# A change to a kernel

A Trainium2 kernel in raw Bass. Each change is traced through the code before it is run; then its result is given, and at the end why.

## The inputs

From the reference program:

~~~python
kernel_name = 'mk_gnn_preln_d4_gnn_r32_d9e126'
~~~

The reference program's inputs, by name, type and shape:

~~~text
x: float32 [3125, 16]
src: int32 [100000]
dst: int32 [100000]
edge_attr_16: float32 [100000, 16]
edge_type_8: int32 [100000]
edge_weight: float32 [100000]
L0_gnn_edge_emb: float32 [8, 256]
L0_gnn_w_ih: float32 [48, 16]
L0_gnn_w_hh: float32 [48, 16]
L0_gnn_b_ih: float32 [48]
L0_gnn_b_hh: float32 [48]
L1_gnn_W_msg: float32 [16, 256]
L1_gnn_b_msg: float32 [256]
L1_gnn_W_attn: float32 [16, 256]
L1_gnn_b_attn: float32 [256]
L2_gnn_w0: float32 [16, 128]
L2_gnn_b0: float32 [128]
L2_gnn_w1: float32 [128, 128]
L2_gnn_b1: float32 [128]
L2_gnn_w2: float32 [128, 128]
L2_gnn_b2: float32 [128]
L2_gnn_w3: float32 [128, 16]
L2_gnn_b3: float32 [16]
L3_gnn_W1: float32 [64, 32]
L3_gnn_b1: float32 [64]
L3_gnn_W2: float32 [16, 64]
L3_gnn_b2: float32 [16]
~~~

## The kernel

This version passes the check below. Parts that the changes do not touch are left out, as marked.

~~~python
from contextlib import ExitStack
import concourse.bass as bass
from concourse import mybir
ALU = mybir.AluOpType
ACT = mybir.ActivationFunctionType
AX = mybir.AxisListType
F32 = mybir.dt.float32
I32 = mybir.dt.int32
BF16 = mybir.dt.bfloat16
FP16 = mybir.dt.float16
P = 128
N, E, D = 3125, 100000, 16
NB = -(-N // P)
NP = NB * P
TAIL = N - (NB - 1) * P
EP, EC = P, 784
MAIN, REST = E // P, E % P
NX = NB + 1
NS = 8
SC = EC // NS
TB = 8
NT = -(-2 * ((E + NB * (2 * P - 1)) // (2 * P)) // (2 * TB)) * 2 * TB
SLOTS = NT * P
IT = NT // (2 * TB)
ONE, FIELDS, REC = 16, 17, 24
WGT, SRC, TIX, LO, SRCC, KEY, LOE, NF = range(8)
# ... lines 27 to 31 left out
KP = len(PARTS) * K17
BT = 8
# ... lines 34 to 39 left out
AHEAD = 4
class Net:
    pass
def makers(nc, ctx, stage):
    def sb(name, shape, dt=F32):
        return ctx.enter_context(nc.sbuf_tensor(f"{stage}_{name}", shape, dt))
    def ps(name, shape, dt=F32):
        return ctx.enter_context(nc.psum_tensor(f"{stage}_{name}", shape, dt))
    def sem(name):
        made = nc.alloc_semaphore(f"{stage}_{name}")
        ctx.callback(PAST.append, made)
        return made
    return sb, ps, sem
# ... lines 53 to 60 left out
        sb, ps, sem = makers(nc, ctx, "rec")
        dst_i, src_i, typ_i, tmp_i = (sb(n, [EP, EC], I32) for n in ("dst_i", "src_i", "typ_i", "tmp_i"))
# ... lines 63 to 76 left out
        block = ctx.enter_context(nc.Block())
# ... lines 78 to 179 left out
        sb, ps, sem = makers(nc, ctx, "hist")
        hot_lo = sb("hot_lo", [EP, 2, NS // 2, P, 2], BF16)
        hot_hi = sb("hot_hi", [EP, 2, NS // 2, NX, 2], BF16)
# ... lines 183 to 189 left out
        counted, step, mm = sem("counted"), sem("step"), sem("mm")
        block = ctx.enter_context(nc.Block())
# ... lines 192 to 261 left out
        sb, ps, sem = makers(nc, ctx, "rank")
        pair = lambda n: [sem(n + "0"), sem(n + "1")]
        key_row, hi_row = sb("key_row", [EP, 2, NS, EP]), sb("hi_row", [NX, 2, NS, EP])
        hot_lo = sb("hot_lo", [EP, 2, NS // 2, P, 2], BF16)
        hot_hi = sb("hot_hi", [EP, 2, NS // 2, NX, 2], BF16)
# ... lines 267 to 274 left out
        hots, looked, counted = pair("hots"), pair("looked"), pair("counted")
        state, at_row, rec_in, sent = pair("state"), pair("at_row"), pair("rec_in"), pair("sent")
        chain, seeded, loads = sem("chain"), sem("seeded"), sem("loads")
# ... lines 278 to 281 left out
        block = ctx.enter_context(nc.Block())
        @block.sync
        def _(sp):
            with sp.Fori(0, turns) as i:
                for h in range(2):
                    sp.wait_ge(row_used[h], i + 1)
                    sp.dma_start(key_row[:, h], key_rows[bass.ds(2 * i + h, 1)].to_broadcast([EP, NS, EP])).then_inc(row_in[h], 16)
                    sp.dma_start(hi_row[:, h], hi_rows[bass.ds(2 * i + h, 1)].to_broadcast([NX, NS, EP])).then_inc(row_in[h], 16)
# ... lines 290 to 385 left out
        sb, ps, sem = makers(nc, ctx, "wts")
        zeroed, loaded, marks, step, all_in, spread = sem("zeroed"), sem("loaded"), sem("marks"), sem("step"), sem("all_in"), sem("spread")
        w_all, w_part = sb("w_all", [K17, 512]), sb("w_part", [K17, 3, 512], BF16)
        chan, row_i, row_f = sb("chan", [3 * D, 256]), sb("row_i", [3 * D, 1], I32), sb("row_f", [3 * D, 1])
        block = ctx.enter_context(nc.Block())
# ... lines 391 to 410 left out
        def _(pool):
            pool.iota(chan[:, :], pattern=[[1, D], [0, D]], base=0, channel_multiplier=0,
                      allow_small_or_imprecise_dtypes=True).then_inc(marks, 1)
            pool.iota(row_i[:, :], pattern=[[0, 1]], base=0, channel_multiplier=1).then_inc(marks, 1)
# ... lines 415 to 454 left out
        sb, ps, sem = makers(nc, ctx, "bt")
        iota, past = sb("iota", [NB, NT2]), sb("past", [NB, 2, NT2], BF16)
# ... lines 457 to 460 left out
        iota_s, mark_s, past_s, used, step, saved, row_in, ended = map(sem, names)
        block = ctx.enter_context(nc.Block())
        @block.gpsimd
        def _(pool):
            pool.iota(iota[:, :], pattern=[[1, NT2]], base=0, channel_multiplier=0,
                      allow_small_or_imprecise_dtypes=True).then_inc(iota_s, 1)
        @block.sync
        def _(sp):
            with nc.allow_non_contiguous_dma(reason="the ends of 625 buckets, turned"):
                sp.dma_start(m.ends_dram.rearrange("(s b) -> b s", b=NB), m.ends[:, :]).then_inc(saved, 16)
            sp.wait_ge(saved, 16)
            sp.dma_start(row[:, :], m.ends_dram[None, :]).then_inc(row_in, 16)
# ... lines 473 to 511 left out
    total = NT2 // BT
    with ExitStack() as ctx:
        sb, ps, sem = makers(nc, ctx, "adj")
        rec, fld = sb("rec", [P, NT2, 2]), sb("fld", [P, 5, NT2], BF16)
        rest = sb("rest", [P, NT2])
        iota, zeros = sb("iota", [P, P, 2], BF16), sb("zeros", [P, 512])
        now = sb("now", [P, 2, 5, BT], BF16)
        hot, near = sb("hot", [P, 2, BT // 2, P, 2], BF16), sb("near", [P, 2, BT // 2, P, 2], BF16)
        heavy = sb("heavy", [P, 2, 3, BT // 2, P, 2], BF16)
        whole = sb("whole", [P, GROUPS, 512])
        sums = ps("sums", [P, 8 * 512])
        names = ("rec_in", "step", "now_s", "near_s", "hot_s", "done", "evac", "copied", "cleared", "ready")
        rec_in, step, now_s, near_s, hot_s, done, evac, copied, cleared, ready = map(sem, names)
        saved = [sem(f"saved{k}") for k in range(GROUPS)]
        block = ctx.enter_context(nc.Block())
# ... lines 527 to 558 left out
            def spread(h, k):
                return now[:, h, k, :].rearrange("q (a t) -> q a t", t=2)[:, :, None, :].to_broadcast(wide)
# ... lines 561 to 573 left out
        def _(pool):
            with pool.Fori(0, total) as n:
                count = pool.value_load(m.table[0:1, bass.ds(n, 1), BT:BT + 1].rearrange("o n t -> o (n t)"), min_val=1, max_val=8 * NB)
                pool.wait_ge(evac, count)
                pool.sem_inc(ready, 1)
# ... lines 579 to 616 left out
        sb, ps, sem = makers(nc, ctx, stage)
        mean, var, sq, eps = sb("mean", [P, NB]), sb("var", [P, NB]), sb("sq", [P, NB, D]), sb("eps", [P, 1])
        step, var_s, root_s = sem("step"), sem("var_s"), sem("root_s")
        block = ctx.enter_context(nc.Block())
        wide = [P, NB, D]
# ... lines 622 to 640 left out
        def _(act):
            act.wait_ge(var_s, 2)
            nc.scalar.activation(var[:, :], var[:, :], ACT.Sqrt, bias=eps[:, 0:1], scale=1.0 / D).then_inc(root_s, 1)
def type_table(nc, m):
    with ExitStack() as ctx:
        sb, ps, sem = makers(nc, ctx, "typ")
        turned = ps("turned", [D, NP])
        turned_s, rows_s, one = sem("turned_s"), sem("rows_s"), sem("one")
        block = ctx.enter_context(nc.Block())
        @block.tensor
        def _(pe):
            for b in range(NB):
                last = nc.tensor.transpose(turned[:, b * P:(b + 1) * P], m.h[:, b, :], m.ident[:, :])
            last.then_inc(turned_s, 1)
        @block.scalar
        def _(act):
            act.wait_ge(one, 1)
            act.wait_ge(turned_s, 1)
            nc.scalar.copy(m.ht[0:D, :], turned[:, :]).then_inc(rows_s, 1)
        @block.vector
        def _(dve):
            nc.vector.memset(m.ht[:, :], 1.0).then_inc(one, 1)
    with ExitStack() as ctx:
        sb, ps, sem = makers(nc, ctx, "tab")
        table, prod = ps("table", [P, NP]), sb("prod", [P, NP])
        made, out_s, saved = sem("made"), sem("out_s"), sem("saved")
        block = ctx.enter_context(nc.Block())
        @block.tensor
        def _(pe):
            for b in range(NB):
                last = nc.tensor.matmul(table[:, b * P:(b + 1) * P], m.ht[0:D, b * P:(b + 1) * P], m.emb[:, :], start=True,
                                        stop=True, skip_group_check=True)
            last.then_inc(made, 1)
        @block.scalar
        def _(act):
            act.wait_ge(made, 1)
            nc.scalar.copy(prod[:, :], table[:, :]).then_inc(out_s, 1)
        @block.sync
        def _(sp):
            sp.wait_ge(out_s, 1)
            sp.dma_start(m.typed.rearrange("(b q t) d -> q b (t d)", q=P, t=8),
                         prod[:, :].rearrange("q (b c) -> q b c", b=NB)).then_inc(saved, 16)
            sp.wait_ge(saved, 16)
# ... lines 684 to 686 left out
    _, values = nc.values_load_multi_w_load_instructions(m.pair[0:1, bass.ds(pair, n)], engines=[engine], min_val=0, max_val=NB - 1,
                                                         skip_runtime_bounds_check_because=COUNTED)
# ... lines 689 to 693 left out
        last = nc.tensor.matmul(ap[:, c:c + w], m.zero_row[0:1, 0:rows], m.zero_row[0:1, 0:w], start=True, stop=True,
                                skip_group_check=True)
    return last
def middle(nc, m):
    part, groups, DEEP = NT // 8, NT // TB, 24
    turns, wide = NT // 32, 32 * NB
    with ExitStack() as ctx:
        sb, ps, sem = makers(nc, ctx, "mid")
        idx, ring = sb("idx", [P, NT], I32), sb("ring", [P, DEEP, TB, 2 * D])
        rec, split3 = sb("rec", [P, 2, TB, REC]), sb("split3", [P, 2, TB, KP], BF16)
        rest, out = sb("rest", [P, TB, K17]), sb("out", [KP, 2, TB * P], BF16)
        hot_d, hot_s = sb("hot_d", [P, 2, TB, P]), sb("hot_s", [P, 2, TB // 2, P, 2], BF16)
        iota = sb("iota", [P, P, 2], BF16)
        src_i, hi_i, lo_i = (sb(n, [P, NT], I32) for n in ("src_i", "hi_i", "lo_i"))
        real, hi, hot, lo = sb("real", [P, NT]), sb("hi", [P, NT]), sb("hot", [P, NT, NB], BF16), sb("lo", [P, NT], BF16)
# ... lines 709 to 711 left out
        row_n, run, first, off = (sb(n, [NB, NB]) for n in ("row_n", "run", "first", "off"))
# ... lines 713 to 717 left out
        tally, small, shared, sums = ps("tally", [part, 512]), ps("small", [NB, 512]), ps("shared", [P, 512]), ps("sums", [P, 512])
# ... lines 719 to 729 left out
        gathered = [sem(f"gathered{k}") for k in range(4)]
        with ExitStack() as phase:
            load_sb, _, _ = makers(nc, phase, "midl")
            parts = load_sb("parts", [P, 2, part // 2, REC])
# ... lines 734 to 738 left out
        block = ctx.enter_context(nc.Block())
# ... lines 740 to 742 left out
        slot = m.fields
# ... lines 744 to 822 left out
            def link(ins):
                c[0] = c[0] + 1
                ins.then_inc(chain, 1)
                dve.wait_ge(chain, c[0])
# ... lines 827 to 1005 left out
        sb, ps, sem = makers(nc, ctx, "gru")
# ... lines 1007 to 1009 left out
        block = ctx.enter_context(nc.Block())
        @block.tensor
        def _(pe):
            for b in range(NB):
                last = nc.tensor.transpose(turned[:, b * P:(b + 1) * P], m.sums[:, b, 0:D], m.ident[:, :])
            last.then_inc(turned_s, 1)
        @block.vector
        def _(dve):
            nc.vector.memset(mt[:, :], 1.0).then_inc(one, 1)
            dve.wait_ge(one, 1)
            dve.wait_ge(turned_s, 1)
            nc.vector.tensor_copy(mt[0:D, :], turned[:, :]).then_inc(one, 1)
    with ExitStack() as ctx:
        sb, ps, sem = makers(nc, ctx, "gat")
# ... lines 1024 to 1026 left out
        made, act_s, step = sem("made"), sem("act_s"), sem("step")
        block = ctx.enter_context(nc.Block())
# ... lines 1029 to 1069 left out
HB = 4
W40 = D + 3 * D // 2
HT = NT // HB
class Turn:
    def __init__(self, i, p, period):
        self.i, self.p, self.period = i, p, period
        self.n = i * period + p
    def mod(self, k):
        return self.p % k
    def div(self, k):
        return self.i * (self.period // k) + self.p // k
    def plus(self, d):
        return Turn(self.i, self.p + d, self.period)
# ... lines 1083 to 1100 left out
def inside(n, total=HT):
    return not isinstance(n, int) or 0 <= n < total
def wait(eng, sem, value):
    if not isinstance(value, int) or value > 0:
        eng.wait_ge(sem, value)
# ... lines 1106 to 1108 left out
def gather(pool, table, idx, ring, idx_s, gathered, freed, tiles, turns):
# ... lines 1110 to 1117 left out
def attention_rows(nc, m):
    with ExitStack() as ctx:
        sb, ps, sem = makers(nc, ctx, "ar")
        row, rest = sb("row", [P, NB, W40]), sb("rest", [P, NB, D])
        step, saved = sem("step"), sem("saved")
        parts = row[:, :, :].bitcast(BF16)[:, :, 2 * D:2 * W40]
        block = ctx.enter_context(nc.Block())
        @block.vector
        def _(dve):
            nc.vector.tensor_copy(row[:, :, 0:D], m.h[:, :, :])
            split(nc, dve, step, m.h[:, :, :], rest[:, :, :], [parts[:, :, k * D:(k + 1) * D] for k in range(3)])
        @block.sync
        def _(sp):
            sp.wait_ge(step, 4)
            sp.dma_start(m.node40.rearrange("(b q) d -> q b d", q=P), row[:, :, :]).then_inc(saved, 16)
            sp.wait_ge(saved, 16)
# ... lines 1134 to 1141 left out
def segment_max(nc, m):
    with ExitStack() as ctx:
        sb, ps, sem = makers(nc, ctx, "mx")
        idx, ring = sb("idx", [P, NT], I32), sb("ring", [P, AHEAD, HB, W40])
        src_t, src_w = sb("src_t", [3 * D, 2, 512], BF16), sb("src_w", [P, 2, 512])
        feat, far, hot = sb("feat", [KP, 2, 512], BF16), sb("far", [P, 2, 512]), sb("hot", [P, 2, HB, P])
        logit, run, run_e = sb("logit", [P, 2, 512]), sb("run", [P, 2, 2, 512]), sb("run_e", [P, 2, HB, 256])
        src_ps, wide, net = ps("src_ps", [3 * D, 512], BF16), ps("wide", [P, 2, 512]), ps("net", [P, 2, 512])
        back, best = [ps("back0", [P, 2, 256]), ps("back1", [P, 2, 256])], ps("best", [P, 2, 256])
        gathered, loaded = [sem(f"gathered{k}") for k in range(AHEAD)], [sem("loaded0"), sem("loaded1")]
# ... lines 1152 to 1155 left out
        block = ctx.enter_context(nc.Block())
# ... lines 1157 to 1168 left out
        def _(pool):
            gather(pool, m.node40, idx, ring, idx_s, gathered, held, HB, HT)
        @block.vector
        def _(dve):
# ... lines 1173 to 1179 left out
            def turn(q, h):
# ... lines 1181 to 1200 left out
        def _(act):
            def sources(r):
                act.wait_ge(src_s, r.n + 1)
                nc.scalar.copy(src_t[:, r.mod(2)], src_ps[:, :]).then_inc(src_t_s, 1)
                nc.scalar.copy(m.held[:, bass.ds(r.n * HB, HB), :], ring[:, r.mod(AHEAD), :, 0:D]).then_inc(held, 1)
# ... lines 1206 to 1209 left out
            def turn(r):
# ... lines 1211 to 1221 left out
        def _(pe):
            def sources(r):
                slot = r.mod(AHEAD)
# ... lines 1225 to 1242 left out
            def turn(r):
# ... lines 1244 to 1269 left out
        sb, ps, sem = makers(nc, ctx, "spt")
        step = sem("step")
        block = ctx.enter_context(nc.Block())
# ... lines 1273 to 1281 left out
def soft_sums(nc, m):
    turns, sets = NT // 2, 3
    period, last_ones = 12, (NT // 2) % 12
    with ExitStack() as ctx:
        sb, ps, sem = makers(nc, ctx, "sm")
        feat, low = sb("feat", [KP, 2, 512], BF16), sb("low", [P, 2, 512], FP16)
        hot_t, hot = sb("hot_t", [P, 2, 512], BF16), sb("hot", [P, 2, HB, P])
        both = sb("both", [P, 2, 2, 2, 256])
# ... lines 1290 to 1292 left out
        sums = [ps(f"sums{k}", [P, 512]) for k in range(2)]
# ... lines 1294 to 1298 left out
        block = ctx.enter_context(nc.Block())
# ... lines 1300 to 1317 left out
        def _(pool):
            pool.wait_ge(order_in, 32)
            for t in range(NT):
                pool.indirect_dma_start(m.slots2, bass.IndirectOffsetOnAxis(ap=row2[:, t:t + 1], axis=0),
                                        rec2[:, t, :], None).then_inc(m.ordered, 16)
        @block.vector
        def _(dve):
# ... lines 1325 to 1332 left out
            def enter(r):
                k = r.mod(sets)
                wide = [P, 2, 2 * D, D]
# ... lines 1336 to 1345 left out
            def add(r):
# ... lines 1347 to 1350 left out
                wait(dve, kept, r.n)
                nc.vector.tensor_tensor(row, row, sums[r.mod(2)][:, :], ALU.add).then_inc(kept, 1)
            def turn(r):
# ... lines 1354 to 1373 left out
        def _(act):
            def turn(r):
                act.wait_ge(tops_s, r.n + 1)
                wait(act, sums_s, r.n - 1)
                nc.scalar.activation(both[:, r.mod(2), :, 0, :], net_a[r.mod(sets)][:, :, :], ACT.Exp).then_inc(exp_s, 1)
            rounds(act, turns, period, last_ones, turn)
        @block.tensor
        def _(pe):
            values = []
            def network(r):
                k, h = r.mod(sets), r.mod(4) // 2
                if r.mod(2) == 0:
                    pe.wait_ge(loaded[h], (r.div(4) + 1) * 32)
                wait(pe, both_s, r.n - sets + 1)
# ... lines 1388 to 1393 left out
            def top(r, b):
                k, h = r.mod(sets), r.mod(4) // 2
                if r.mod(2) == 0:
                    pe.wait_ge(hot_t_s, r.div(2) + 1)
# ... lines 1398 to 1405 left out
            def spread(r):
                h = r.mod(4) // 2
                if r.mod(2) == 0:
                    pe.wait_ge(hot_s, r.div(2) + 1)
                pe.wait_ge(both_s, r.n + 1)
                wait(pe, kept, r.n - 1)
# ... lines 1412 to 1415 left out
            def turn(r):
# ... lines 1417 to 1425 left out
            first = blocks_of(nc, m, mybir.EngineType.PE, 0, 2)
# ... lines 1427 to 1433 left out
def attend(nc, m):
    with ExitStack() as ctx:
        sb, ps, sem = makers(nc, ctx, "att")
        half = NB // 2 + 1
        none, total = sb("none", [P, half, 256]), sb("total", [P, NB, D])
        step = sem("step")
        block = ctx.enter_context(nc.Block())
        @block.gpsimd
        def _(pool):
            pool.wait_ge(m.ordered, 16 * NT)
        @block.vector
        def _(dve):
            c = [0]
            def link(ins):
                c[0] = c[0] + 1
                ins.then_inc(step, 1)
                dve.wait_ge(step, c[0])
            for b in (slice(0, half), slice(half, NB)):
                den, num = m.acc[:, b, 0:256], m.acc[:, b, 256:512]
                now = none[:, 0:b.stop - b.start, :]
# ... lines 1454 to 1458 left out
            nc.vector.tensor_tensor(m.x[:, :, :], m.x[:, :, :], total[:, :, :], ALU.add).then_inc(step, 1)
def convolve(nc, m, stage, layer, width):
    with ExitStack() as ctx:
        sb, ps, sem = makers(nc, ctx, stage)
        sums = ps("sums", [width, NP])
        made, done = sem("made"), sem("done")
        block = ctx.enter_context(nc.Block())
        @block.sync
        def _(sp):
            for s in range(RING, NB):
                load_strip(nc, m, sp, NB * layer + s)
        @block.vector
        def _(dve):
            dve.wait_ge(made, 1)
            nc.vector.tensor_tensor(m.agg[0:width, :], sums[:, :], m.dinv_row[0:width, :], ALU.mult).then_inc(done, 1)
        @block.tensor
        def _(pe):
            for b in range(NB):
                nc.tensor.matmul(sums[:, b * P:(b + 1) * P], m.g[:, b, 0:width], m.twice[:, :], start=b % 4 == 0, stop=False,
                                 skip_group_check=True)
# ... lines 1479 to 1488 left out
def dense(nc, m, stage, k):
    with ExitStack() as ctx:
        sb, ps, sem = makers(nc, ctx, stage)
        out = ps("out", [P, NP])
        made, done = sem("made"), sem("done")
        block = ctx.enter_context(nc.Block())
        @block.tensor
        def _(pe):
            for c in range(0, NP, 512):
                w = min(512, NP - c)
                last = nc.tensor.matmul(out[:, c:c + w], m.conv_w[k][:, :], m.agg[0:D, c:c + w], start=True, stop=True)
            last.then_inc(made, 1)
        @block.scalar
        def _(act):
            act.wait_ge(made, 1)
            nc.scalar.activation(m.hidden[:, :], out[:, :], ACT.Relu, bias=m.conv_b[k][:, 0:1]).then_inc(done, 1)
def project(nc, m, stage, k, width, activate):
    with ExitStack() as ctx:
        sb, ps, sem = makers(nc, ctx, stage)
        out = ps("out", [P, NB, width])
        made, scaled, ready = sem("made"), sem("scaled"), sem("ready")
        block = ctx.enter_context(nc.Block())
        @block.scalar
        def _(act):
            if activate:
                nc.scalar.activation(m.hidden[:, :], m.agg[:, :], ACT.Relu, bias=m.conv_b[k - 1][:, 0:1]).then_inc(ready, 1)
        @block.tensor
        def _(pe):
            if activate:
                pe.wait_ge(ready, 1)
            for b in range(NB):
                last = nc.tensor.matmul(out[:, b, :], m.hidden[:, b * P:(b + 1) * P], m.conv_w[k][:, :], start=True, stop=True,
                                        skip_group_check=True)
            last.then_inc(made, 1)
        @block.vector
        def _(dve):
            dve.wait_ge(made, 1)
            nc.vector.tensor_tensor(m.g[:, :, 0:width], out[:, :, :], m.dinv[:, :, None].to_broadcast([P, NB, width]),
                                    ALU.mult).then_inc(scaled, 1)
        @block.sync
        def _(sp):
            for s in range(RING):
                load_strip(nc, m, sp, NB * k + s)
def close_convolutions(nc, m):
    with ExitStack() as ctx:
        sb, ps, sem = makers(nc, ctx, "clo")
        out = ps("out", [P, 512])
        ready, made, done = sem("ready"), sem("made"), sem("done")
        block = ctx.enter_context(nc.Block())
        @block.scalar
        def _(act):
            nc.scalar.activation(m.hidden[0:D, :], m.agg[0:D, :], ACT.Identity, bias=m.conv_b[3][:, 0:1]).then_inc(ready, 1)
        @block.tensor
        def _(pe):
            pe.wait_ge(ready, 1)
            for b in range(NB):
                last = nc.tensor.transpose(out[:, b * D:(b + 1) * D], m.hidden[0:D, b * P:(b + 1) * P], m.ident[0:D, 0:D])
            last.then_inc(made, 1)
        @block.vector
        def _(dve):
            dve.wait_ge(made, 1)
            nc.vector.tensor_tensor(m.x[:, :, :], m.x[:, :, :], out[:, 0:NB * D].rearrange("q (b d) -> q b d", d=D),
                                    ALU.add).then_inc(done, 1)
def node_factors(nc, m):
    with ExitStack() as ctx:
        sb, ps, sem = makers(nc, ctx, "nf")
        saved, loaded, scaled = sem("saved"), sem("loaded"), sem("scaled")
        block = ctx.enter_context(nc.Block())
        @block.vector
        def _(dve):
            nc.vector.tensor_scalar(m.twice[:, :], m.ident[:, :], 2.0, None, ALU.mult).then_inc(scaled, 1)
            nc.vector.tensor_tensor(m.g[:, :, 0:D], m.h[:, :, :], m.dinv[:, :, None].to_broadcast([P, NB, D]), ALU.mult).then_inc(scaled, 1)
# ... lines 1561 to 1570 left out
HW = D + 4
def sheaf_rows(nc, m):
    with ExitStack() as ctx:
        sb, ps, sem = makers(nc, ctx, "shr")
        wide, rest = sb("wide", [P, NB, HW]), sb("rest", [P, NB, HW])
        filled, step, saved = sem("filled"), sem("step"), sem("saved")
        block = ctx.enter_context(nc.Block())
        @block.vector
        def _(dve):
            nc.vector.memset(wide[:, :, :], 0.0).then_inc(filled, 1)
            dve.wait_ge(filled, 1)
            nc.vector.tensor_copy(wide[:, :, 0:D], m.h[:, :, :]).then_inc(filled, 1)
            nc.vector.tensor_copy(wide[:, :, D], m.dis[:, :]).then_inc(filled, 1)
            dve.wait_ge(filled, 3)
            split(nc, dve, step, wide[:, :, :], rest[:, :, :], [m.wide3[:, :, k, :] for k in range(3)])
        @block.sync
        def _(sp):
            sp.wait_ge(filled, 3)
            sp.dma_start(m.node20.rearrange("(b q) d -> q b d", q=P), wide[:, :, :]).then_inc(saved, 16)
            sp.wait_ge(saved, 16)
def sheaf_messages(nc, m):
    total = NT // TB
# ... lines 1593 to 1617 stand in the diff
            def load(q, h):
                n = 2 * q + h
                wait(sp, hot_t_s, n - 1)
                sp.dma_start(low[:, h], low_rows[bass.ds(n, 1)].to_broadcast([P, TB * P])).then_inc(loaded[h], 16)
            batches(sp, total, 3, 1, load)
        @block.vector
        def _(dve):
            def far_hots(r):
                n, q, h = r.n, r.div(2), r.mod(2)
# ... lines 1627 to 1647 stand in the diff
                def link(ins):
                    c[0] = c[0] + 1
                    ins.then_inc(chain, 1)
# ... lines 1651 to 1666 stand in the diff
                    link(nc.vector.tensor_reduce(dot[:, :, :], sq[:, :, :, :], AX.X, ALU.add))
                    link(nc.vector.scalar_tensor_tensor(msg[:, :, :, :].rearrange("q t a d -> q (t a) d"),
# ... lines 1669 to 1700 stand in the diff
                act.wait_ge(et_s, n + 1)
                nc.scalar.copy(ends_t[:, :], et_ps[:, :]).then_inc(ends_t_s, 1)
                for half in range(2):
# ... lines 1704 to 1727 stand in the diff
                        for part in range(3):
                            last = nc.tensor.matmul(xd[:, j, :], hot_t[:, j * P:(j + 1) * P],
                                                    m.wide3[:, bass.ds(b, 1), part, :].rearrange("q o c -> q (o c)"), start=part == 0,
# ... lines 1731 to 1736 stand in the diff
                    last = nc.tensor.transpose(et_ps[:, j * P:(j + 1) * P], ends[:, h, j, :, :].rearrange("q a d -> q (a d)"), m.ident[:, :])
                last.then_inc(et_s, 1)
            def network(n):
                pe.wait_ge(ends_t_s, n + 1)
                for c in range(0, TB * P, 512):
                    nc.tensor.matmul(hid_ps[:, c:c + 512], m.mlp1[:, :], ends_t[:, c:c + 512], start=True, stop=True).then_inc(hp_s, 1)
# ... lines 1743 to 1765 stand in the diff
                    turned_ends(n + 1, 1 - h)
                if inside(n - 1, total):
                    spread(n - 1, 1 - h)
                if inside(n + 1, total):
                    network(n + 1)
                if inside(n + 2, total):
                    far_ends(q + 1, h)
# ... lines 1773 to 1778 stand in the diff
            far_ends(0, 1)
# ... lines 1780 to 1836 stand in the diff
        done, saved = sem("done"), sem("saved")
        block = ctx.enter_context(nc.Block())
        @block.vector
        def _(dve):
            nc.vector.scalar_tensor_tensor(m.x[:, :, :].rearrange("q b d -> q (b d)"), m.h[:, :, :].rearrange("q b d -> q (b d)"), 0.0,
                                           m.x[:, :, :].rearrange("q b d -> q (b d)"), ALU.max, ALU.add).then_inc(done, 1)
        @block.sync
        def _(sp):
            sp.wait_ge(done, 1)
            sp.dma_start(out[0:(NB - 1) * P, :].rearrange("(b q) d -> q b d", q=P), m.x[:, 0:NB - 1, :]).then_inc(saved, 16)
            sp.dma_start(out[(NB - 1) * P:N, :], m.x[0:TAIL, NB - 1, :]).then_inc(saved, 16)
            sp.wait_ge(saved, 32)
# ... lines 1849 to 1852 left out
def build(nc, a, out):
    PAST.clear()
# ... lines 1855 to 1863 left out
    m.typed, m.node20 = dram("typed", [NP * 8, D]), dram("node20", [NP, HW])
    m.slots2, m.base2, m.ends_dram = dram("slots2", [SLOTS2 + SLOTS, 2]), dram("base2", [NT * NB]), dram("ends_dram", [NB * NB])
    m.near, m.rec2_dram = dram("near", [NB, P, ROW]), dram("rec2_dram", [P, NT, 2])
    m.row2_dram = nc.dram_tensor("row2_dram", [P, NT], I32).ap()
    m.dinv_dram = dram("dinv_dram", [NP])
    with ExitStack() as ctx:
        def on(scope):
            return lambda name, shape, dt=F32: scope.enter_context(nc.sbuf_tensor(name, shape, dt))
        sb = on(ctx)
        m.pool_passed, m.pe_passed = ctx.enter_context(nc.semaphore("pool_passed")), ctx.enter_context(nc.semaphore("pe_passed"))
        m.ordered = ctx.enter_context(nc.semaphore("ordered"))
        m.fields = sb("fields", [P, NT, NF])
        m.ident_bf, m.widen, m.w6 = sb("ident_bf", [P, P], BF16), sb("widen", [3 * D, 256], BF16), sb("w6", [KP, 512], BF16)
        m.ident, m.below, m.above = (sb(n, [P, P]) for n in ("ident", "below", "above"))
        m.iota_row, m.iota_col = sb("iota_row", [P, P]), sb("iota_col", [P, 1])
        m.zero_row = sb("zero_row", [1, 512])
        m.pair = sb("pair", [1, NT // 2], I32)
        m.ends = sb("ends", [NB, NB])
# ... lines 1882 to 1888 left out
        m.mlp1, m.mlp_b1, m.mlp2, m.mlp_b2 = sb("mlp1", [2 * D, P]), sb("mlp_b1", [P, 1]), sb("mlp2", [P, 2 * D]), sb("mlp_b2", [P, 2 * D])
        early = ExitStack()
        m.blk_hot = on(early)("blk_hot", [NB, NT])
        with ExitStack() as scope:
            rb = on(scope)
# ... lines 1894 to 1902 left out
        with ExitStack() as scope:
            rb = on(scope)
# ... lines 1905 to 1912 left out
        with ExitStack() as scope:
            rb = on(scope)
            m.rec2, m.row2 = rb("rec2", [P, NT, 2]), rb("row2", [P, NT], I32)
            m.top3, m.held = rb("top3", [P, NB, 3, 256], BF16), rb("held", [P, NT, D])
            normalise(nc, m, "n1")
            attention_rows(nc, m)
            with ExitStack() as tops:
# ... lines 1920 to 1922 left out
            m.acc = rb("acc", [P, NB, 512])
# ... lines 1924 to 1926 left out
        with ExitStack() as scope:
            rb = on(scope)
            m.table, m.marks = rb("table", [1, NT2 // BT, BT + 1], I32), rb("marks", [1, NB, 8], I32)
            bucket_table(nc, m)
            adjacency(nc, m)
        with ExitStack() as scope:
            rb = on(scope)
            m.strips, m.twice = rb("strips", [P, RING, NP]), rb("twice", [P, P])
            m.strip_in = [scope.enter_context(nc.semaphore(f"strip_in{k}")) for k in range(RING)]
            m.strip_used = scope.enter_context(nc.semaphore("strip_used"))
            m.g, m.agg, m.hidden, m.dinv_row = rb("g", [P, NB, P]), rb("agg", [P, NP]), rb("hidden", [P, NP]), rb("dinv_row", [P, NP])
# ... lines 1938 to 1942 left out
            convolve(nc, m, "c1", 1, P)
            project(nc, m, "p2", 2, P, True)
            convolve(nc, m, "c2", 2, P)
            project(nc, m, "p3", 3, D, True)
            convolve(nc, m, "c3", 3, D)
# ... lines 1948 to 1958 stand in the diff
    import concourse.bacc as _bacc
    from concourse import mybir as _mybir
    from concourse.bass_utils import run_bass_kernel_spmd as _run
    nc = _bacc.Bacc("TRN2", target_bir_lowering=False, num_devices=1)
    arrays, aps = {}, {}
# ... lines 1964 to 1971 left out
~~~

## The check

Each version is built for the chip and then run in the instruction-level simulator with its race detector on. The run must end, and the outputs must be finite and agree with the reference within bounds. A version can fail by a data race, a semaphore race, a deadlock, NaN or inf, wrong values, a read of memory that it has not written, or a refusal by the build. The simulator fills memory that was never written with NaN and refuses most reads of bytes that still belong to an earlier tile.

## Change 1, to the kernel above

~~~diff
--- before.py
+++ after.py
@@ -1593,25 +1593,37 @@
     with ExitStack() as ctx:
         sb, ps, sem = makers(nc, ctx, "sh")
         idx, ring, low = sb("idx", [P, NT], I32), sb("ring", [P, AHEAD, TB, HW]), sb("low", [P, 2, TB * P], FP16)
-        hot, hot_t = sb("hot", [P, 2, TB // 2, P, 2], BF16), sb("hot_t", [P, TB * P], BF16)
-        lows, iota = sb("lows", [P, NT], BF16), sb("iota", [P, P, 2], BF16)
+        hi_i, lo_i, hi, real = sb("hi_i", [P, NT], I32), sb("lo_i", [P, NT], I32), sb("hi", [P, NT]), sb("real", [P, NT])
+        lows, iota = sb("lows", [P, total, 2 * TB], BF16), sb("iota", [P, P, 2], BF16)
+        hot_16, hot = sb("hot_16", [P, 2, TB, P, 2], BF16), sb("hot", [P, 2, TB, P, 2])
+        hot_t, outer = sb("hot_t", [P, TB * P], BF16), sb("outer", [P, 2, TB, NB * D])
         ends, ends_t, hid = sb("ends", [P, 2, TB, 2, D]), sb("ends_t", [2 * D, TB * P]), sb("hid", [P, TB * P])
         vec, sq, swap = sb("vec", [P, TB, 2, D]), sb("sq", [P, TB, 2, D]), sb("swap", [P, TB, 2, D])
         norm, dot, coef, msg = sb("norm", [P, TB, 2]), sb("dot", [P, TB, 2]), sb("coef", [P, 2, TB]), sb("msg", [P, TB, 2, D])
-        rest, three, both = sb("rest", [P, TB, D]), sb("three", [P, 2, TB, 3 * D], BF16), sb("both", [P, 2, TB, 2, D])
+        both = sb("both", [P, 2, TB, 2, D])
         xd, et_ps, hid_ps = ps("xd", [P, TB, HW]), ps("et_ps", [2 * D, TB * P]), ps("hid_ps", [P, TB * P])
-        v_ps, sums = ps("v_ps", [P, TB, 2 * D]), ps("sums", [P, 512])
+        shared, sums, far_sums = ps("shared", [P, 512]), ps("sums", [P, 512]), ps("far_sums", [P, 512])
+        v_ps = shared[:, 0:TB * 2 * D].rearrange("q (t c) -> q t c", c=2 * D)
+        hot_hi = shared[:, 256:256 + TB * NB].rearrange("q (t s) -> q t s", s=NB)
         gathered, loaded = [sem(f"gathered{k}") for k in range(AHEAD)], [sem("loaded0"), sem("loaded1")]
-        names = ("idx_s", "hot_t_s", "hot_s", "xd_s", "ends_s", "et_s", "ends_t_s", "hp_s", "hid_s", "v_s", "vec_s", "norm_s",
-                 "root_s", "three_s", "kept_s", "used", "chain")
-        (idx_s, hot_t_s, hot_s, xd_s, ends_s, et_s, ends_t_s, hp_s, hid_s, v_s, vec_s, norm_s, root_s, three_s,
-         kept_s, used, chain) = map(sem, names)
-        block = ctx.enter_context(nc.Block())
-        LINKS = 17
+        names = ("idx_s", "step", "hot_t_s", "hot_s", "cast_s", "xd_s", "ends_s", "near_s", "coef_s", "et_s", "ends_t_s", "hp_s", "hid_s",
+                 "v_s", "bias_s", "sq_s", "norm_s", "root_s", "swap_s", "both_s", "hi_s", "outer_s", "used", "far_used", "chain")
+        (idx_s, step, hot_t_s, hot_s, cast_s, xd_s, ends_s, near_s, coef_s, et_s, ends_t_s, hp_s, hid_s,
+         v_s, bias_s, sq_s, norm_s, root_s, swap_s, both_s, hi_s, outer_s, used, far_used, chain) = map(sem, names)
+        block = ctx.enter_context(nc.Block())
+        LINKS = 10
         shape = [P, TB, 2, D]
         @block.gpsimd
         def _(pool):
-            gather(pool, m.node20, idx, ring, idx_s, gathered, ends_s, TB, total)
+            pool.wait_ge(idx_s, 1)
+            for n in range(total):
+                if n >= AHEAD:
+                    pool.wait_ge(coef_s, n - AHEAD + 1)
+                    pool.wait_ge(near_s, n - AHEAD + 1)
+                for j in range(TB):
+                    t = n * TB + j
+                    pool.indirect_dma_start(ring[:, n % AHEAD, j, :], None, m.node20,
+                                            bass.IndirectOffsetOnAxis(ap=idx[:, t:t + 1], axis=0)).then_inc(gathered[n % AHEAD], 16)
         @block.sync
         def _(sp):
             low_rows = m.low_row.rearrange("(c n) -> c n", n=TB * P)
@@ -1627,21 +1639,32 @@
                 dve.wait_ge(loaded[h], (q + 1) * 16)
                 wait(dve, xd_s, n)
                 nc.vector.tensor_scalar(hot_t[:, :], low[:, h], m.iota_col[:, 0:1], None, ALU.is_equal).then_inc(hot_t_s, 1)
-            def spread_hots(n, h):
-                wait(dve, used, n - 1)
-                wide = [P, TB // 2, P, 2]
-                now = lows[:, bass.ds(n * TB, TB)].rearrange("q (a t) -> q a t", t=2)
-                nc.vector.tensor_tensor(hot[:, h], now[:, :, None, :].to_broadcast(wide), iota[:, None, :, :].to_broadcast(wide),
+            def hots(r):
+                n, h = r.n, r.mod(2)
+                wait(dve, cast_s, n - 1)
+                wide = [P, TB, P, 2]
+                now = lows[:, bass.ds(n, 1), :].rearrange("q o (a t) -> q (o a) t", t=2)
+                nc.vector.tensor_tensor(hot_16[:, h], now[:, :, None, :].to_broadcast(wide), iota[:, None, :, :].to_broadcast(wide),
                                         ALU.is_equal).then_inc(hot_s, 1)
             def gather_ends(r):
                 n, h, slot = r.n, r.mod(2), r.mod(AHEAD)
+                dve.wait_ge(xd_s, n + 1)
+                nc.vector.tensor_copy(ends[:, h, :, 1, :], xd[:, :, 0:D]).then_inc(ends_s, 1)
                 dve.wait_ge(gathered[slot], (r.div(AHEAD) + 1) * 16 * TB)
-                dve.wait_ge(xd_s, n + 1)
-                nc.vector.tensor_copy(ends[:, h, :, 0, :], ring[:, slot, :, 0:D])
-                nc.vector.tensor_copy(coef[:, h, :], ring[:, slot, :, D])
-                nc.vector.tensor_copy(ends[:, h, :, 1, :], xd[:, :, 0:D]).then_inc(ends_s, 1)
-                dve.wait_ge(ends_s, n + 1)
-                nc.vector.tensor_tensor(coef[:, h, :], xd[:, :, D], coef[:, h, :], ALU.mult).then_inc(vec_s, 1)
+                wait(dve, both_s, n - 1)
+                nc.vector.tensor_tensor(coef[:, h, :], xd[:, :, D], ring[:, slot, :, D], ALU.mult).then_inc(coef_s, 1)
+            def spread_far(r):
+                n, h = r.n, r.mod(2)
+                now = bass.ds(n * TB, TB)
+                wait(dve, outer_s, n)
+                nc.vector.tensor_tensor(hot_hi, hi[:, now][:, :, None].to_broadcast([P, TB, NB]),
+                                        m.iota_row[:, None, 1:NB + 1].to_broadcast([P, TB, NB]), ALU.is_equal).then_inc(hi_s, 1)
+                wait(dve, far_used, n - 1)
+                dve.wait_ge(both_s, n + 1)
+                dve.wait_ge(hi_s, n + 1)
+                nc.vector.tensor_tensor(outer[:, h].rearrange("q t (s d) -> q t s d", d=D),
+                                        both[:, h, :, 0, :][:, :, None, :].to_broadcast([P, TB, NB, D]),
+                                        hot_hi[:, :, :, None].to_broadcast([P, TB, NB, D]), ALU.mult).then_inc(outer_s, 1)
             def turn(r):
                 n, h = r.n, r.mod(2)
                 c = [LINKS * n]
@@ -1651,16 +1674,19 @@
                     dve.wait_ge(chain, c[0])
                 def flat(t):
                     return t[:, :, :, :].rearrange("q t a d -> q t (a d)")
-                spread_hots(n, h)
+                hots(r)
                 dve.wait_ge(v_s, 2 * n + 2)
-                link(nc.vector.tensor_tensor(flat(vec), v_ps[:, :, :], m.mlp_b2[:, None, :].to_broadcast([P, TB, 2 * D]), ALU.add))
-                link(nc.vector.tensor_tensor(sq[:, :, :, :], vec[:, :, :, :], vec[:, :, :, :], ALU.mult))
-                nc.vector.tensor_reduce(norm[:, :, :], sq[:, :, :, :], AX.X, ALU.add).then_inc(norm_s, 1)
+                nc.vector.tensor_tensor(flat(vec), v_ps[:, :, :], m.mlp_b2[:, None, :].to_broadcast([P, TB, 2 * D]), ALU.add).then_inc(bias_s, 1)
                 if inside(n + 2, total):
                     far_hots(r.plus(2))
+                dve.wait_ge(sq_s, n + 1)
+                nc.vector.tensor_reduce(norm[:, :, :], sq[:, :, :, :], AX.X, ALU.add).then_inc(norm_s, 1)
+                if inside(n - 1, total):
+                    spread_far(r.plus(-1))
                 dve.wait_ge(root_s, n + 1)
                 link(nc.vector.tensor_scalar(norm[:, :, :], norm[:, :, :], 1e-12, None, ALU.max))
                 link(nc.vector.reciprocal(norm[:, :, :], norm[:, :, :]))
+                dve.wait_ge(bias_s, n + 1)
                 link(nc.vector.tensor_tensor(vec[:, :, :, :], vec[:, :, :, :], norm[:, :, :, None].to_broadcast(shape), ALU.mult))
                 def reflect(y):
                     link(nc.vector.tensor_tensor(sq[:, :, :, :], vec[:, :, :, :], y, ALU.mult))
@@ -1669,32 +1695,40 @@
                                                         vec[:, :, :, :].rearrange("q t a d -> q (t a) d"), 2.0,
                                                         dot[:, :, :].rearrange("q t a -> q (t a)")[:, :, None].to_broadcast([P, 2 * TB, D]),
                                                         ALU.mult, ALU.mult))
+                dve.wait_ge(near_s, n + 1)
                 reflect(ends[:, h])
-                nc.vector.tensor_tensor(swap[:, :, 1, :], ends[:, h, :, 0, :], msg[:, :, 0, :], ALU.subtract)
-                link(nc.vector.tensor_tensor(swap[:, :, 0, :], ends[:, h, :, 1, :], msg[:, :, 1, :], ALU.subtract))
+                nc.vector.tensor_tensor(swap[:, :, 1, :], ends[:, h, :, 0, :], msg[:, :, 0, :], ALU.subtract).then_inc(swap_s, 1)
+                nc.vector.tensor_tensor(swap[:, :, 0, :], ends[:, h, :, 1, :], msg[:, :, 1, :], ALU.subtract).then_inc(swap_s, 1)
+                dve.wait_ge(swap_s, 2 * n + 2)
                 reflect(swap[:, :, :, :])
                 link(nc.vector.tensor_tensor(msg[:, :, :, :], swap[:, :, :, :], msg[:, :, :, :], ALU.subtract))
-                wait(dve, kept_s, n - 1)
-                link(nc.vector.tensor_tensor(both[:, h, :, :, :].rearrange("q t a d -> q t (a d)"), flat(msg),
-                                             coef[:, h, :, None].to_broadcast([P, TB, 2 * D]), ALU.mult))
                 wait(dve, used, n - 1)
-                near = both[:, h, :, 1, :]
-                link(nc.vector.tensor_copy(three[:, h, :, 0:D], near))
-                link(nc.vector.tensor_tensor(rest[:, :, :], near, three[:, h, :, 0:D], ALU.subtract))
-                link(nc.vector.tensor_copy(three[:, h, :, D:2 * D], rest[:, :, :]))
-                nc.vector.tensor_tensor(three[:, h, :, 2 * D:3 * D], rest[:, :, :], three[:, h, :, D:2 * D],
-                                        ALU.subtract).then_inc(three_s, 1)
+                nc.vector.tensor_tensor(both[:, h, :, :, :].rearrange("q t a d -> q t (a d)"), flat(msg),
+                                        coef[:, h, :, None].to_broadcast([P, TB, 2 * D]), ALU.mult).then_inc(both_s, 1)
                 if inside(n + 2, total):
                     gather_ends(r.plus(2))
             nc.vector.tensor_copy(idx[:, :], m.fields[:, :, SRC]).then_inc(idx_s, 1)
-            nc.vector.tensor_copy(lows[:, :], m.fields[:, :, LO])
-            nc.vector.tensor_copy(iota[:, :, :], m.iota_row[:, :, None].to_broadcast([P, P, 2]))
+            dve.wait_ge(idx_s, 1)
+            nc.vector.tensor_single_scalar(hi_i[:, :], idx[:, :], 7, ALU.logical_shift_right).then_inc(step, 1)
+            nc.vector.tensor_single_scalar(lo_i[:, :], idx[:, :], P - 1, ALU.bitwise_and).then_inc(step, 1)
+            nc.vector.tensor_scalar(real[:, :], m.fields[:, :, LO], 0.0, None, ALU.is_ge).then_inc(step, 1)
+            dve.wait_ge(step, 3)
+            nc.vector.scalar_tensor_tensor(hi[:, :], hi_i[:, :], 1.0, real[:, :], ALU.add, ALU.mult).then_inc(step, 1)
+            nc.vector.tensor_copy(lows[:, :, 0:TB], m.fields[:, :, LO].rearrange("q (n t) -> q n t", t=TB)).then_inc(step, 1)
+            nc.vector.tensor_copy(lows[:, :, TB:2 * TB], lo_i[:, :].rearrange("q (n t) -> q n t", t=TB)).then_inc(step, 1)
+            nc.vector.tensor_copy(iota[:, :, :], m.iota_row[:, :, None].to_broadcast([P, P, 2])).then_inc(step, 1)
+            dve.wait_ge(step, 7)
             for k in range(2):
                 far_hots(Turn(0, k, AHEAD))
                 gather_ends(Turn(0, k, AHEAD))
             rounds(dve, total, AHEAD, AHEAD, turn)
+            spread_far(Turn((total - 1) // AHEAD, (total - 1) % AHEAD, AHEAD))
             dve.wait_ge(used, total)
-            nc.vector.tensor_tensor(m.h[:, :, :], m.h[:, :, :], sums[:, 0:NB * D].rearrange("q (b d) -> q b d", d=D), ALU.add).then_inc(norm_s, 1)
+            nc.vector.tensor_tensor(m.h[:, :, :], m.h[:, :, :], sums[:, 0:NB * D].rearrange("q (b d) -> q b d", d=D), ALU.add).then_inc(step, 1)
+            dve.wait_ge(step, 8)
+            dve.wait_ge(far_used, total)
+            nc.vector.tensor_tensor(m.h[:, :, :], m.h[:, :, :], far_sums[:, 0:NB * D].rearrange("q (b d) -> q b d", d=D),
+                                    ALU.add).then_inc(step, 1)
         @block.scalar
         def _(act):
             def network(n):
@@ -1704,24 +1738,39 @@
                     act.wait_ge(hp_s, 2 * n + half + 1)
                     nc.scalar.activation(hid[:, half * 512:(half + 1) * 512], hid_ps[:, half * 512:(half + 1) * 512], ACT.Relu,
                                          bias=m.mlp_b1[:, 0:1]).then_inc(hid_s, 1)
-            def turn(q, h):
-                n = 2 * q + h
+            def near_ends(r):
+                n, h, slot = r.n, r.mod(2), r.mod(AHEAD)
+                act.wait_ge(gathered[slot], (r.div(AHEAD) + 1) * 16 * TB)
+                nc.scalar.copy(ends[:, h, :, 0, :], ring[:, slot, :, 0:D]).then_inc(near_s, 1)
+            def turn(r):
+                n, h = r.n, r.mod(2)
+                act.wait_ge(bias_s, n + 1)
+                nc.scalar.activation(sq[:, :, :, :], vec[:, :, :, :], ACT.Square).then_inc(sq_s, 1)
                 act.wait_ge(norm_s, n + 1)
                 nc.scalar.activation(norm[:, :, :], norm[:, :, :], ACT.Sqrt).then_inc(root_s, 1)
                 if inside(n + 1, total):
                     network(n + 1)
-                act.wait_ge(three_s, n + 1)
-                nc.scalar.copy(m.parts[:, bass.ds(n * TB, TB), :], both[:, h, :, 0, :]).then_inc(kept_s, 1)
+                act.wait_ge(hot_s, n + 1)
+                wait(act, used, n - 1)
+                wait(act, far_used, n - 1)
+                nc.scalar.copy(hot[:, h], hot_16[:, h]).then_inc(cast_s, 1)
+                if inside(n + 2, total):
+                    act.wait_ge(swap_s, 2 * n + 2)
+                    near_ends(r.plus(2))
+            for k in range(2):
+                near_ends(Turn(0, k, AHEAD))
             network(0)
-            batches(act, total, 1, 1, turn)
+            rounds(act, total, AHEAD, AHEAD, turn)
         @block.tensor
         def _(pe):
             clear(nc, m, sums[:, :])
+            clear(nc, m, far_sums[:, :])
             def far_ends(q, h):
                 n = 2 * q + h
                 blocks = blocks_of(nc, m, mybir.EngineType.PE, n * (TB // 2), TB // 2)
                 pe.wait_ge(hot_t_s, n + 1)
-                wait(pe, vec_s, n)
+                wait(pe, ends_s, n)
+                wait(pe, coef_s, n)
                 for k in range(TB // 2):
                     b = blocks[k]
                     for j in (2 * k, 2 * k + 1):
@@ -1731,6 +1780,7 @@
                                                     stop=part == 2, skip_group_check=True)
                 last.then_inc(xd_s, 1)
             def turned_ends(n, h):
+                pe.wait_ge(near_s, n + 1)
                 pe.wait_ge(ends_s, n + 1)
                 pe.sem_inc(m.pe_passed, 1)
                 for j in range(TB):
@@ -1743,23 +1793,29 @@
             def vectors(n, half):
                 pe.wait_ge(hid_s, 2 * n + half + 1)
                 if half == 0:
-                    wait(pe, norm_s, n)
+                    wait(pe, bias_s, n)
+                    wait(pe, outer_s, n - 1)
                 for j in range(half * TB // 2, (half + 1) * TB // 2):
                     last = nc.tensor.matmul(v_ps[:, j, :], hid[:, j * P:(j + 1) * P], m.mlp2[:, :], start=True, stop=True,
                                             skip_group_check=True)
                 last.then_inc(v_s, 1)
             def spread(n, h):
                 blocks = blocks_of(nc, m, mybir.EngineType.PE, n * (TB // 2), TB // 2)
-                pe.wait_ge(hot_s, n + 1)
-                pe.wait_ge(three_s, n + 1)
+                pe.wait_ge(cast_s, n + 1)
+                pe.wait_ge(both_s, n + 1)
                 for k in range(TB // 2):
                     b = blocks[k]
                     for j in (2 * k, 2 * k + 1):
-                        for part in range(3):
-                            last = nc.tensor.matmul(sums[:, bass.ds(b * D, D)], hot[:, h, k, :, j % 2],
-                                                    three[:, h, j, part * D:(part + 1) * D], start=False, stop=True,
-                                                    skip_group_check=True)
+                        last = nc.tensor.matmul(sums[:, bass.ds(b * D, D)], hot[:, h, k, :, j % 2], both[:, h, j, 1, :], start=False,
+                                                stop=True, skip_group_check=True)
                 last.then_inc(used, 1)
+            def sources(n, h, first, end):
+                pe.wait_ge(outer_s, n + 1)
+                for j in range(first, end):
+                    last = nc.tensor.matmul(far_sums[:, 0:NB * D], hot[:, h, TB // 2 + j // 2, :, j % 2], outer[:, h, j, :], start=False,
+                                            stop=True, skip_group_check=True)
+                if end == TB:
+                    last.then_inc(far_used, 1)
             def turn(q, h):
                 n = 2 * q + h
                 if inside(n + 1, total):
@@ -1773,6 +1829,8 @@
                 if inside(n + 1, total):
                     for half in range(2):
                         vectors(n + 1, half)
+                if inside(n - 1, total):
+                    sources(n - 1, 1 - h, 0, TB)
             far_ends(0, 0)
             turned_ends(0, 0)
             network(0)
@@ -1780,57 +1838,9 @@
             for half in range(2):
                 vectors(0, half)
             batches(pe, total, 1, 3, turn)
-            spread(total - 1, (total - 1) % 2)
-def to_sources(nc, m):
-    total = NT // TB
-    with ExitStack() as ctx:
-        sb, ps, sem = makers(nc, ctx, "srl")
-        src_i, hi_i, lo_i = (sb(n, [P, NT], I32) for n in ("src_i", "hi_i", "lo_i"))
-        hi, lo, real = sb("hi", [P, NT]), sb("lo", [P, NT]), sb("real", [P, NT])
-        hot_lo, hot_hi = sb("hot_lo", [P, 2, TB, P]), sb("hot_hi", [P, TB, NB])
-        outer = sb("outer", [P, 2, TB, NB * D])
-        sums = ps("sums", [P, 512])
-        step, hi_s, outer_s, used = sem("step"), sem("hi_s"), sem("outer_s"), sem("used")
-        block = ctx.enter_context(nc.Block())
-        @block.vector
-        def _(dve):
-            nc.vector.tensor_scalar(real[:, :], m.fields[:, :, LO], 0.0, None, ALU.is_ge)
-            nc.vector.tensor_copy(src_i[:, :], m.fields[:, :, SRC]).then_inc(step, 1)
-            dve.wait_ge(step, 1)
-            nc.vector.tensor_single_scalar(hi_i[:, :], src_i[:, :], 7, ALU.logical_shift_right).then_inc(step, 1)
-            nc.vector.tensor_single_scalar(lo_i[:, :], src_i[:, :], P - 1, ALU.bitwise_and).then_inc(step, 1)
-            dve.wait_ge(step, 3)
-            nc.vector.tensor_copy(lo[:, :], lo_i[:, :])
-            nc.vector.scalar_tensor_tensor(hi[:, :], hi_i[:, :], 1.0, real[:, :], ALU.add, ALU.mult).then_inc(step, 1)
-            dve.wait_ge(step, 4)
-            def turn(q, h):
-                n = 2 * q + h
-                now = bass.ds(n * TB, TB)
-                nc.vector.tensor_tensor(hot_hi[:, :, :], hi[:, now][:, :, None].to_broadcast([P, TB, NB]),
-                                        m.iota_row[:, None, 1:NB + 1].to_broadcast([P, TB, NB]), ALU.is_equal).then_inc(hi_s, 1)
-                wait(dve, used, n - 1)
-                nc.vector.tensor_tensor(hot_lo[:, h], lo[:, now][:, :, None].to_broadcast([P, TB, P]),
-                                        m.iota_row[:, None, :].to_broadcast([P, TB, P]), ALU.is_equal)
-                dve.wait_ge(hi_s, n + 1)
-                nc.vector.tensor_tensor(outer[:, h].rearrange("q t (s d) -> q t s d", d=D),
-                                        m.parts[:, now, :][:, :, None, :].to_broadcast([P, TB, NB, D]),
-                                        hot_hi[:, :, :, None].to_broadcast([P, TB, NB, D]), ALU.mult).then_inc(outer_s, 1)
-                dve.wait_ge(outer_s, n + 1)
-            batches(dve, total, 3, 1, turn)
-            dve.wait_ge(used, total)
-            nc.vector.tensor_tensor(m.h[:, :, :], m.h[:, :, :], sums[:, 0:NB * D].rearrange("q (b d) -> q b d", d=D),
-                                    ALU.add).then_inc(step, 1)
-        @block.tensor
-        def _(pe):
-            clear(nc, m, sums[:, :])
-            def turn(q, h):
-                n = 2 * q + h
-                pe.wait_ge(outer_s, n + 1)
-                for j in range(TB):
-                    last = nc.tensor.matmul(sums[:, 0:NB * D], hot_lo[:, h, j, :], outer[:, h, j, :], start=False, stop=True,
-                                            skip_group_check=True)
-                last.then_inc(used, 1)
-            batches(pe, total, 1, 1, turn)
+            last = total - 1
+            spread(last, last % 2)
+            sources(last, last % 2, 0, TB)
 def finish(nc, m, out):
     with ExitStack() as ctx:
         sb, ps, sem = makers(nc, ctx, "fin")
@@ -1948,11 +1958,10 @@
             close_convolutions(nc, m)
         with ExitStack() as scope:
             rb = on(scope)
-            m.parts, m.wide3 = rb("parts", [P, NT, D]), rb("wide3", [P, NB, 3, HW], BF16)
+            m.wide3 = rb("wide3", [P, NB, 3, HW], BF16)
             normalise(nc, m, "n3")
             sheaf_rows(nc, m)
             sheaf_messages(nc, m)
-            to_sources(nc, m)
             finish(nc, m, out)
 def kernel(**inputs):
     import numpy as _np
~~~

### Trace

1. The diff, hunk by hunk.
- 1593: new SBUF `hi_i`, `lo_i`, `hi`, `real`, `hot_16`, fp32 `hot`, `outer`; `lows` doubled; PSUM `shared` holds `v_ps` and `hot_hi`; `far_sums` added; `LINKS = 10`; the gather is written out, waiting on `coef_s` and `near_s`.
- 1627: `hots` fills `hot_16`; `gather_ends` loses two copies and its `ends_s` wait; new `spread_far` (`hi_s`, `outer_s`).
- 1651: the square moves to ScalarE (`bias_s`, `sq_s`).
- 1669: `swap_s`, `both_s`; `three` and `rest` go; new prologue; two final adds into `m.h`.
- 1704: ScalarE gains `near_ends`, Square and the cast.
- 1731 to 1780: PE waits renamed, fp32 `spread`, new `sources`, `to_sources` removed.
- 1948: `m.parts` and the `to_sources` call removed.

2. Sizes. (100000 + 25·255) // 512 = 207, doubled 414, rounded up to 16: NT = 416, total = 52. PSUM: `xd` 640 B is one bank, `et_ps` and `hid_ps` two each, `shared`, `sums`, `far_sums` one each, so 8 of 8 banks. `hot_hi` covers columns 256 to 456 of 512. Among the SBUF changes are `hot_16` 8 KiB, `hot` 16 KiB and `outer` 25,600 B, against a removed `m.parts` of 26,624 B. The outer allocations are left out, so no total can be formed.

3. Links. max, reciprocal, multiply, two `reflect` calls of 3, and the last subtract give 3 + 6 + 1 = 10, matching `LINKS`.

4. Prologue. Three `step` increments precede `wait_ge(step, 3)`, four more precede `wait_ge(step, 7)`, and each wait takes the full count. The final adds are separated by `wait_ge(step, 8)`, and `far_sums` is read behind `far_used` ≥ 52. `lows` columns 0:8 hold destinations and 8:16 sources. Pairs a = 0..3 serve `hot[:, h, k]` in `spread`, and pairs 4..7 serve `TB // 2 + j // 2` in `sources`. For j = 7 that is pair 7, lane 1, column 15, the source of tile 7.

5. Operands. `hot_hi` is an fp32 PSUM write. The `outer` multiply, the `coef` multiply and the bias add each take one PSUM input. The new matmuls of `spread` and `sources` are fp32 on both sides, at most 400 columns wide. `far_sums` is written by `clear` first, then accumulated with `start=False`; no later `start=True` matmul is printed for that bank.

6. Bank `shared`: can PE write `v_ps` while VectorE touches `hot_hi`? The Trainium skill, "PSUM — Partial Sum Buffer", states that two engines on one bank and quadrant collide even at disjoint columns. `spread_far(n-1)` runs in vector turn n, after `dve.wait_ge(v_s, 2 * n + 2)`, so `vectors(n)` is complete. `vectors(n+1)` waits `bias_s` ≥ n+1 and `outer_s` ≥ n. For n = 5, `spread_far(4)` brings `outer_s` to 5 and `vectors(6)` waits for 5. For n = 0, `vectors(1)` needs only `bias_s` ≥ 1, and `spread_far(0)` follows `v_s` ≥ 4. The final `spread_far(51)` follows `v_s` ≥ 104. The rewrite of `hot_hi` sits behind `wait(dve, outer_s, n)`. The bank has one user at a time.

7. Bank `xd` and `hot_t`. `far_ends(n)` waits `ends_s` ≥ n and `coef_s` ≥ n, both readers of the previous `xd`. `far_hots` keeps `wait(dve, xd_s, n)`.

8. Ring. n = 4 reuses slot 0 behind `coef_s` ≥ 1 and `near_s` ≥ 1, its two readers. Readers wait 128·(n // 4 + 1): 128 for n = 3, 1664 for n = 51. The next DMAs on that semaphore are issued only after both readers finish, so no foreign increment fills the count.

9. `ends[:, h, :, 0, :]`, ScalarE writing for n+2. Vector readers of turn n: `reflect` is linked, and the swap is covered by `swap_s` ≥ 2n+2. The PE transposes of n are covered by `act.wait_ge(et_s, n + 1)` in `network(n)`, earlier in the stream. For `ends[:, h, :, 1, :]`, VectorE has passed `swap_s` and `v_s` ≥ 2n+2, and the latter lies downstream of `et_s` through ScalarE.

10. `vec`, `sq`, `norm`. Does the bias add of turn n overwrite `vec` under a reader? The last reader is the linked third step of the second `reflect`. Square(n) writes `sq` after `bias_s`, which follows the linked reduce of turn n−1. The first `reflect` rewrites `sq` after `root_s`, downstream of `norm_s`. The reduce into `norm` follows the linked multiply of the turn before. The scaling of `vec` follows `root_s`; Square is covered by the earlier `sq_s` wait.

11. `coef`, `msg`, `both`. Is the unlinked `both` multiply covered?
- `gather_ends(2)` waits `both_s` ≥ 1 before rewriting `coef[:, 0]`, the increment of turn 0.
- The read of `coef(n)` is reached through `coef_s` ≥ n+1 in `far_ends(n+1)`, which precedes `vectors(n)` on PE (shown in the prologue and in `turn`), and then `v_s`.
- For n = 51 no `far_ends(52)` exists. `coef(51)` is written at the end of turn 49, and every link of turn 50 completes behind it on the in-order vector queue. This is the thinnest spot.
- `msg` is rewritten in turn n+1 after `spread_far(n)` waited `both_s` ≥ n+1.
- `both[:, h]` of n is rewritten behind `used` ≥ n−1 for PE. Its vector reader `outer(n-2)` is covered by `wait(dve, outer_s, n)` with argument n−1.

12. `hot_16`, `hot`, `outer`. `hots(2)` waits `cast_s` ≥ 1. The cast of n waits `hot_s`, and `used` and `far_used` ≥ n−1. `sources(n)` has no `cast_s` wait of its own, but `spread(n)` waits on it earlier in the same PE turn and in the epilogue. `outer[:, h]` is rewritten behind `far_used` ≥ n−1.

13. Can the streams wait in a circle? PE turn n runs `turned_ends(n+1)`, `spread(n-1)`, `network(n+1)`, `far_ends(n+2)`, `vectors(n+1)`, `sources(n-1)`.
- `turned_ends(n+1)` needs `near_s` from scalar turn n−1, which needs `swap_s` of vector turn n−1 and `far_used` ≥ n−2 from PE turn n−1.
- `far_ends(n+2)` needs `far_hots` of vector turn n, which needs `v_s` and `xd_s` from PE turn n−1.
- `vectors(n+1)` needs `hid_s` from scalar turn n after `norm_s`, and `spread_far(n-1)`, which needs `far_used` ≥ n−2 from PE turn n−1.
- The cast of n waits `far_used` ≥ n−1, from PE turn n−1.
- `gather_ends(n+2)` waits `xd_s` from PE turn n, whose needs come earlier in vector turn n.
- Prologue: `near_ends(0)` and `near_ends(1)` need only gathers. `far_ends(0, 1)` needs `gather_ends(0)`.
- End: `sources(51)` needs `outer_s` = 52, issued before `dve.wait_ge(used, total)`.
Every wait points backwards.

14. Values. `outer` uses `both[:, h, :, 0, :]`, formerly copied to `m.parts`. Padding has `hi` = 0 and matches none of 1..25. Integers below 128 are exact in bf16. An fp32 matmul replaces the three-part split; `to_sources` summed by one too. The bodies of `rounds`, `batches` and `clear` are left out.

15. Weighing. No certain fault appears in the printed lines. The riskiest new access is `hot_hi` sharing a bank with `v_ps`, closed by `wait(pe, outer_s, n - 1)` and the `v_s` wait. What remains possible is the unformed SBUF total. The forecast is a pass.

Verdict before the run: it passes the check (chance of passing: 66 in 100).

### Result

The version passed the check. It also gave the right result on a Trainium2 chip.

## Why change 1 passed

A near version failed with a data race:

~~~text
PsumBankConflict: PSUM bank conflict (core 0): PE WRITE(sh_shared) and the earlier DVE READ(sh_shared) both use PSUM bank 0, partitions 0-31, and nothing orders them: the earlier instruction is DVE instruction #7149 and engine PE is only synchronized with DVE instructions through #7147.
Prior Instruction I-27564 : DVE TensorTensor wait:S[sh_hi_s]>=1 out=[dt.float32@sh_outer_set:[[6400, 128], [1, 3200]]] in=[dt.float32@sh_both_set:[[512, 128], [32, 8], [0, 25], [1, 16]], dt.float32@sh_shared_set+256:[[512, 128], [1, 200], [0, 16]]] op=AluOpType.mult  update:S[sh_outer_s]++1
[cut]
~~~

From that version to this one:

~~~diff
--- before.py
+++ after.py
@@ -1602,7 +1602,7 @@
         norm, dot, coef, msg = sb("norm", [P, TB, 2]), sb("dot", [P, TB, 2]), sb("coef", [P, 2, TB]), sb("msg", [P, TB, 2, D])
         both = sb("both", [P, 2, TB, 2, D])
-        shared, et_ps, hid_ps = ps("shared", [P, 512]), ps("et_ps", [2 * D, TB * P]), ps("hid_ps", [P, TB * P])
-        v_ps, sums, far_sums = ps("v_ps", [P, TB, 2 * D]), ps("sums", [P, 512]), ps("far_sums", [P, 512])
-        xd = shared[:, 0:TB * HW].rearrange("q (t c) -> q t c", c=HW)
+        xd, et_ps, hid_ps = ps("xd", [P, TB, HW]), ps("et_ps", [2 * D, TB * P]), ps("hid_ps", [P, TB * P])
+        shared, sums, far_sums = ps("shared", [P, 512]), ps("sums", [P, 512]), ps("far_sums", [P, 512])
+        v_ps = shared[:, 0:TB * 2 * D].rearrange("q (t c) -> q t c", c=2 * D)
         hot_hi = shared[:, 256:256 + TB * NB].rearrange("q (t s) -> q t s", s=NB)
         gathered, loaded = [sem(f"gathered{k}") for k in range(AHEAD)], [sem("loaded0"), sem("loaded1")]
@@ -1795,4 +1795,5 @@
                 if half == 0:
                     wait(pe, bias_s, n)
+                    wait(pe, outer_s, n - 1)
                 for j in range(half * TB // 2, (half + 1) * TB // 2):
                     last = nc.tensor.matmul(v_ps[:, j, :], hid[:, j * P:(j + 1) * P], m.mlp2[:, :], start=True, stop=True,
~~~

The most fragile place is the PSUM budget. `xd`, `shared`, `sums` and `far_sums` take one bank each, and `et_ps` and `hid_ps` take two each, which fills all 8. So in this layout `hot_hi`, kept in PSUM, shares a bank with a PE output. The Trainium skill, "PSUM — Partial Sum Buffer", states that two engines on one bank and quadrant collide even at disjoint columns, so the guard goes by bank.

Here `hot_hi` lies beside `v_ps`, and both directions are ordered. `spread_far(n-1)` runs after `dve.wait_ge(v_s, 2 * n + 2)`. The next PE write, `vectors(n+1)`, waits for `bias_s` ≥ n+1 and, through `wait(pe, outer_s, n - 1)`, for `outer_s` ≥ n, which is the increment of that `spread_far`.

In the near version `hot_hi` shared `shared` with `xd`. The message names the DVE multiply that updates `sh_outer_s` and reads `sh_shared_set+256`, which is `hot_hi`, and a later PE write to `sh_shared`. `xd` is the only PE output in that tensor there, so the writer is a `far_ends` matmul. `far_ends` waits on `hot_t_s`, `ends_s` and `coef_s`; for n+2 these increments all precede `spread_far(n-1)` in the vector stream, so none covers it. The fix moved the sharing to `v_ps` and added the wait. No run of the present layout without that wait is shown.

The trace in hindsight. Step 6 decided it, naming both waits that keep `shared` to one user. Step 2 is false on the tile count: it divides by 512, but `2 * P` is 256, so (100000 + 25·255) // 256 = 415, doubled 830, rounded up to 16: NT = 832, total = 104, and `m.parts` held 53,248 B. The end counts of steps 4, 6, 11 and 13 inherit the error: the last turn is 103, `far_sums` is read behind `far_used` ≥ 104, the final `spread_far(103)` follows `v_s` ≥ 208, and `sources(103)` needs `outer_s` = 104. Step 13 also says twice that `far_used` ≥ n−2 comes from PE turn n−1; it comes from `sources(n-3)` in PE turn n−2. Neither error changes the ordering arguments.

The simulator pass settles the unformed SBUF total of step 2, since the build accepted it, and the checker raised nothing on the last-turn `coef` read of step 11, which is `coef(103)`. Steps 5, 13 and 14 rested on the left-out bodies of `clear`, `rounds` and `batches`.

To carry over. When a change packs a tensor that VectorE writes and reads into the spare columns of a PSUM bank that matmuls also write, check both directions by bank, not by column. Every PE write must be ordered after the last VectorE access to that bank and quadrant, and every VectorE access after the last PE write.
